# A change to a kernel

A Trainium2 kernel in raw Bass. Each change is traced through the code before it is run; then its result is given, and at the end why.

## The inputs

From the reference program:

~~~python
kernel_name = 'mk_decoder_postln_d1_seqx_r4_e0d5b6'
~~~

The reference program's inputs, by name, type and shape:

~~~text
x: float32 [2, 1024, 256]
ctx_1024: float32 [2, 77, 256]
mask_BxSxS2_ik1: int32 [2, 1024, 77]
L0_attn_Wq: float32 [256, 256]
L0_attn_Wk: float32 [256, 256]
L0_attn_Wv: float32 [256, 256]
L0_xattn_Wq: float32 [256, 256]
L0_xattn_bq: float32 [256]
L0_xattn_Wk: float32 [256, 256]
L0_xattn_bk: float32 [256]
L0_xattn_Wv: float32 [256, 256]
L0_xattn_bv: float32 [256]
L0_xattn_Wo: float32 [256, 256]
L0_xattn_bo: float32 [256]
L0_ffn_Wg: float32 [256, 8]
L0_ffn_bg: float32 [8]
L0_ffn_W1: float32 [8, 256, 512]
L0_ffn_b1: float32 [8, 512]
L0_ffn_W2: float32 [8, 512, 256]
L0_ffn_b2: float32 [8, 256]
L0_ffn_gamma: float32 [256]
L0_ffn_beta: float32 [256]
~~~

## The kernel

This version passes the check below. Parts that the changes do not touch are left out, as marked.

~~~python
from contextlib import ExitStack
import concourse.bass as bass
from concourse import mybir
ALU = mybir.AluOpType
ACT = mybir.ActivationFunctionType
AX_X = mybir.AxisListType.X
F32 = mybir.dt.float32
BF16 = mybir.dt.bfloat16
I32 = mybir.dt.int32
U32 = mybir.dt.uint32
P = 128
B, S, D = 2, 1024, 256
H, HD = 16, 16
SC = 77
NE, F = 8, 512
NT = B * S // P
C2 = D // P
TG = B * S // 512
GH = 4
# ... lines 20 to 26 left out
EPS = 1e-5
# ... lines 28 to 45 left out
KROWS = 98
AHEAD = 6
Q_BLOCKS = ((0, 0, 3), (48, 0, 2), (80, 0, 1))
# ... lines 49 to 55 stand in the diff
HT = NT // 2
# ... lines 57 to 64 stand in the diff
            return ctx.enter_context(nc.sbuf_tensor(name, shape, dt))
        def sem(name):
            return ctx.enter_context(nc.semaphore(name))
        bank = [ctx.enter_context(nc.psum_tensor(f"bank{i}", [P, 512], F32)) for i in range(4, 8)]
        quad = ctx.enter_context(nc.psum_tensor("quad", [P, 4, 512], F32))
        bank = [quad[:, i, :] for i in range(4)] + [b[:, :] for b in bank]
        scratch = {w: nc.dram_tensor(f"{w}_parts", (2 * B, 3, HD, 2 * GH * S), BF16, kind="Internal").ap()
# ... lines 72 to 83 stand in the diff
        wqkv = sb("wqkv", [P, 3, C2, D])
        w_in = {n: wqkv[:, i, :, :] for i, n in enumerate(("wq", "wk", "wv"))}
# ... lines 86 to 94 stand in the diff
        ctxT = context.enter_context(nc.sbuf_tensor("ctxT", [P, C2, B * SC], F32))
        k2T = context.enter_context(nc.sbuf_tensor("k2T", [P, 2, B * SC], F32))
        v2 = context.enter_context(nc.sbuf_tensor("v2", [SC, B, D], F32))
        context.close()
        top = sb("top", [P, NT, 8])
        topi = sb("topi", [P, NT, 8], U32)
        topf = sb("topf", [P, NT, 8])
        pick = sb("pick", [P, 2, NT, NE])
        chosen = sb("chosen", [P, NT, NE], BF16)
        spot = sb("spot", [P, HT, NE])
        spots = sb("spots", [P, 2, HT, NE])
        rowf = sb("rowf", [P, 2, NT])
        rowof = sb("rowof", [P, 2, NT], U32)
        gw = sb("gw", [P, NT, 4])
# ... lines 109 to 120 stand in the diff
        rows = {n: sb(f"{n}_row", [P, D]) for n in ("cbv", "cbo", "gamma", "beta")}
        cbq, cbk = sb("cbq", [P, 2]), sb("cbk", [P, 2])
        wg = sb("wg", [P, C2, NE])
# ... lines 124 to 144 left out
        zeros = sb1("zeros", [P, 512])
# ... lines 146 to 164 left out
        sum2 = sb2("sum2", [P, SR, H])
        inv2 = sb2("inv2", [P, SR, H])
        pT = sb2("pT", [P, 2, VC, 512])
# ... lines 168 to 174 stand in the diff
        hl = sb("hl", [P, 2, FC, P], BF16)
        ysb = sb("ysb", [P, YB, D])
        yg = sb("yg", [P, HT, 2, D])
        b2 = sb("b2", [P, NE, D])
        loaded = {n: sem(n) for n in ("const_loaded", "soon_loaded", "late_loaded")}
        w_loaded = [sem(f"w_loaded{i}") for i in range(3)]
        xT_loaded = [sem(f"xT_loaded{i}") for i in range(TG)]
# ... lines 182 to 199 left out
        s2_ready, s2_taken, s2_max, s2_shifted, p2_exp = map(sem, ("s2_ready", "s2_taken", "s2_max", "s2_shifted", "p2_exp"))
        s2_summed, s2_recip, p2_done, p2_turned, pT_done = map(sem, ("s2_summed", "s2_recip", "p2_done", "p2_turned", "pT_done"))
        o2_ready, o2T_done = sem("o2_ready"), sem("o2T_done")
        y2_ready, y2_done = sem("y2_ready"), sem("y2_done")
        x2_done, x2_turned, x2T_done, xrow_done, xlow_done = map(sem, ("x2_done", "x2_turned", "x2T_done", "xrow_done", "xlow_done"))
        logits_ready, gap_done, gap_exp, stat_done, mom_done = map(sem, ("logits_ready", "gap_done", "gap_exp", "stat_done", "mom_done"))
        pool_chain, xb_done = sem("pool_chain"), sem("xb_done")
# ... lines 207 to 213 left out
        filled, scattered = [sem(f"filled{h}") for h in range(2)], [sem(f"scattered{h}") for h in range(2)]
        chosen_done, ranks_ready, row_done, tab_done = map(sem, ("chosen_done", "ranks_ready", "row_done", "tab_done"))
        xb_loaded = [sem(f"xb_loaded{i}") for i in range(XB)]
        xb_turned, xbT_done = sem("xb_turned"), sem("xbT_done")
# ... lines 218 to 228 stand in the diff
        DIVIDED = ((1,), (1, 2), (), (1,))
        START2 = (2, 3, 5)
        LOGITS = [bank[i][:, 0:4 * NE] for i in (0, 1, 2, 3)]
        RANKS = [bank[3][:, 128 * h:128 * h + (HT + 1) * NE].rearrange("p (n e) -> p n e", e=NE) for h in range(2)]
# ... lines 233 to 244 stand in the diff
            for g in range(TG):
                sp.dma_start(xT[:, :, g * 512:(g + 1) * 512],
                             t["xT"].rearrange("(c p) n -> p c n", p=P)[:, :, g * 512:(g + 1) * 512]).then_inc(xT_loaded[g], 16)
                if g == 0:
                    for i, n in enumerate(("wk", "wv")):
                        sp.dma_start(w_in[n][:, :, :], t[n + "T"].rearrange("(c p) n -> p c n", p=P)).then_inc(w_loaded[i + 1], 16)
                    sp.dma_start(ident[:, :], t["ident"]).then_inc(loaded["const_loaded"], 16)
            def load_late():
# ... lines 253 to 257 left out
                with nc.allow_non_contiguous_dma(reason="the small bias of the experts goes over the partitions"):
                    for dst, src in late:
                        sp.dma_start(dst, src).then_inc(loaded["late_loaded"], 16)
            def store_parts(n):
                g, job = n // 4, n % 4
                w, half, b = "qk"[job // 2], job % 2, g // 2
                sp.wait_ge(parts_done, n + 1)
                for part in range(3):
                    layout = {"q": "d (h j s) -> h j d s", "k": "d (j h s) -> h j d s"}[w]
                    dst = scratch[w][b * 2 + half, part, :, :].rearrange(layout, h=2, s=512)[g % 2]
                    sp.dma_start(dst, parts[:, n % 3, part, :]).then_inc(parts_stored[n % 3], 16)
            def load_group(pair, slot):
                for row, part, n in Q_BLOCKS:
                    src = scratch["q"][bass.ds(pair, 1), part:part + n, :, :].rearrange("o r d (h g s) -> g (o r d) h s", h=2, g=2)[slot]
                    sp.dma_start(qstack[slot][row:row + n * HD, :, :, :].rearrange("p h j s -> p h (j s)"), src).then_inc(stack_loaded[slot], 16)
                for row, part, n in K_BLOCKS:
                    src = scratch["k"][bass.ds(pair, 1), part:part + n, :, :].rearrange("o r d (g s) -> g (o r d) s", g=2)[slot]
                    sp.dma_start(kstack[slot][row:row + n * HD, :, :].rearrange("p j s -> p (j s)"), src).then_inc(stack_loaded[slot], 16)
                sp.dma_start(vslot[slot][:, :, :, :].rearrange("p k j c -> p (k j c)"),
                             v_all[:, bass.ds(pair * 2 + slot, 1), :, :, :].rearrange("p o k j c -> p (o k j c)")).then_inc(vslot_loaded[slot], 16)
            def load_negmax(rows_done, k1):
                slot, half = unit_slot(k1), k1 % 2
                sp.wait_ge(neg_rows, rows_done)
# ... lines 281 to 285 left out
            for i in range(3):
                sp.wait_ge(parts_stored[i], 48 * len(range(i, 8, 3)))
            sp.wait_ge(v_done, 4)
# ... lines 289 to 295 left out
            for i in range(3):
                sp.wait_ge(parts_stored[i], 48 * len(range(i, QK_JOBS, 3)))
            sp.wait_ge(v_done, V_JOBS)
            sp.wait_ge(v2_done, 1)
            sp.wait_ge(v2_zeroed, 1)
            for h, s0, n, c, row in V_RUNS:
                sp.dma_start(vbd[row:row + n, :, :, c, h * HD:(h + 1) * HD].rearrange("p b h d -> p (b h) d"),
                             v2[s0:s0 + n, :, :].rearrange("p b (h d) -> p (b h) d", h=2)[:, :, h * HD:(h + 1) * HD]).then_inc(v2_placed, 16)
            def sp_unit(it, k, last):
# ... lines 305 to 307 left out
                if k % 2 == 1 and not last:
                    sp.wait_ge(probs_used, u * STEPS + (STEPS + PR))
# ... lines 310 to 316 left out
            for k in range(2):
                sp.wait_ge(w_stored[k], NE * 16)
            sp.wait_ge(o_normed, UNITS + 1)
            sp.dma_start(w1[:, :, :, :, :].rearrange("p e h c f -> p (e h c f)"), w1d.rearrange("p e n -> p (e n)")).then_inc(w_loaded_all, 16)
            sp.dma_start(w2[:, :, :, :, :].rearrange("p e h c f -> p (e h c f)"), w2d.rearrange("p e n -> p (e n)")).then_inc(w_loaded_all, 16)
            def load_block(m):
                h, i = m // HB, m % HB
                if i == 0:
# ... lines 325 to 336 stand in the diff
                    else:
                        sp.wait_ge(last_done, n - (NT - 4) + 1)
                    sp.dma_start(out_v[:, n, :], acc[:, n, :]).then_inc(out_stored, 16)
            out_v = t["out"].rearrange("(n p) d -> p n d", p=P)
# ... lines 341 to 357 stand in the diff
            def project(g, between=lambda: None):
                pe.wait_ge(xT_loaded[g], 16)
                for job in range(4):
# ... lines 361 to 422 left out
            pe.wait_ge(loaded["soon_loaded"], 16 * SOON)
# ... lines 424 to 469 left out
            def scores2(n, half):
# ... lines 471 to 480 left out
                if half == 1:
                    mm.then_inc(s2_ready, 1)
# ... lines 483 to 494 left out
            def values2(g):
                pe.wait_ge(pT_done, 12 * g + 12)
                pe.wait_ge(q2_done, min(2 * g + 4, 2 * TG))
                if g:
                    pe.wait_ge(y2_done, 4 * g)
                if g == TG - 1:
                    pe.wait_ge(x2T_done, 2 * (TG - 1))
                for half in range(2):
# ... lines 503 to 505 left out
                    mm.then_inc(o2_ready, 1)
# ... lines 507 to 513 left out
            def turn_x2(g):
                pe.wait_ge(x2_done, g * 4 + 4)
                if g:
                    pe.wait_ge(x2T_done, g * 2)
                else:
                    pe.wait_ge(y2_done, 4 * (TG - 1))
# ... lines 520 to 531 left out
            def rank(g):
                h = g // 2
                pe.wait_ge(chosen_done, g + 1)
                if h:
                    pe.wait_ge(tab_done, h)
                    pe.wait_ge(logits_taken, TG)
# ... lines 538 to 637 left out
            def turn_block(m):
                pe.wait_ge(xb_loaded[m % XB], 16 * (m // XB) + 16)
# ... lines 640 to 646 left out
            def hidden(m):
                h, i = m // HB, m % HB
                pe.wait_ge(tab_done, h + 1)
# ... lines 650 to 665 left out
            def output(m, e):
                pe.wait_ge(hl_done, m + 1)
                if m >= 2:
                    pe.wait_ge(y_done, m - 1)
                elif m == 1:
                    pe.wait_ge(x2T_done, C2 * TG)
# ... lines 672 to 681 left out
            for m in range(BLOCKS):
# ... lines 683 to 687 left out
                if m == 0:
                    pe.wait_ge(y_done, 1)
# ... lines 690 to 696 left out
        def _(dve):
            def split(n):
                hi, mid, low = (parts[:, n % 3, i, :] for i in range(3))
                dve.wait_ge(hi_done, n + 1)
                dve.tensor_tensor(rest[:, n % 2, :], bank[QK_BANK[n]], hi, ALU.subtract).then_inc(rest_done, 1)
# ... lines 702 to 704 left out
                dve.tensor_tensor(low, rest[:, n % 2, :], mid, ALU.subtract).then_inc(parts_done, 1)
# ... lines 706 to 708 left out
            dve.tensor_tensor(v2[:, :, :], bank[7][0:SC, :].rearrange("p (b d) -> p b d", b=B),
                              rows["cbv"][0:SC, :].rearrange("p (o d) -> p o d", o=1).to_broadcast([SC, B, D]), ALU.add).then_inc(v2_done, 1)
            made = [0]
            def constant(ins):
                ins.then_inc(constants_set, 1)
# ... lines 714 to 718 left out
            def reduce_max(u, k, p):
                dve.wait_ge(max_ready, u * 16 + p + 1)
                dve.tensor_reduce(rowmax[:, k % 2, p:p + 1], quad[:, 2 * (p % 2):2 * (p % 2) + 2, :].rearrange("p a n -> p (a n)"),
                                  AX_X, ALU.max).then_inc(max_taken, 1)
            def negate(u, k):
                m, hi, low = rowmax[:, k % 2, :], negparts[:, k % 2, 0:16], negparts[:, k % 2, 16:32]
                dve.wait_ge(max_taken, u * 16 + 18)
                dve.tensor_scalar(hi, m, -1.0, None, ALU.mult).then_inc(neg_hi, 1)
                dve.wait_ge(neg_hi, u + 1)
                dve.scalar_tensor_tensor(low, m, -1.0, hi, ALU.mult, ALU.subtract).then_inc(neg_parts, 1)
# ... lines 729 to 737 left out
            links = [0]
            def mark(ins):
                ins.then_inc(chain, 1)
                links[0] += 1
                return links[0]
            def link(ins):
                dve.wait_ge(chain, mark(ins))
            roots = [0]
            MEAN, VAR, RSTD, T0, T1, ROOT = range(6)
            def start_moments(lo, hi):
                row = [lnv[:, i, lo:hi] for i in range(8)]
                me, ve, mo, vo = (stats[:, lo:hi, i] for i in (1, 2, 4, 5))
                dve.tensor_tensor(row[T1], ve, vo, ALU.add).then_inc(chain, 1)
                dve.tensor_tensor(row[MEAN], me, mo, ALU.add).then_inc(chain, 1)
                links[0] += 2
                link(dve.tensor_tensor(row[T0], me, mo, ALU.subtract))
                dve.tensor_scalar(row[MEAN], row[MEAN], 0.5, None, ALU.mult).then_inc(chain, 1)
                dve.tensor_tensor(row[T0], row[T0], row[T0], ALU.mult).then_inc(chain, 1)
                links[0] += 2
                link(dve.tensor_scalar(row[T1], row[T1], 1.0 / D, EPS, ALU.mult, ALU.add))
                dve.scalar_tensor_tensor(row[VAR], row[T0], 0.25, row[T1], ALU.mult, ALU.add).then_inc(root_wanted, 1)
            def root_moments(lo, hi):
                row = [lnv[:, i, lo:hi] for i in range(8)]
                roots[0] += 1
                dve.wait_ge(root_done, roots[0])
                link(dve.tensor_tensor(row[T0], row[ROOT], row[ROOT], ALU.mult))
                link(dve.scalar_tensor_tensor(row[T0], row[T0], -0.5, row[VAR], ALU.mult, ALU.mult))
                link(dve.scalar_tensor_tensor(row[RSTD], row[T0], 1.5, row[ROOT], ALU.add, ALU.mult))
            def moments(lo, hi):
                start_moments(lo, hi)
                root_moments(lo, hi)
# ... lines 769 to 783 left out
            def norm_x1(g):
# ... lines 785 to 787 left out
                for i in range(4):
                    n = g * 4 + i
                    dve.tensor_scalar(x1[:, i, :], xres[:, n, :], lnv[:, MEAN, n:n + 1], lnv[:, RSTD, n:n + 1],
                                      ALU.subtract, ALU.mult).then_inc(x1_done, 1)
            def take(n):
                dve.wait_ge(s2_ready, n + 1)
# ... lines 794 to 800 left out
                dve.tensor_reduce(max2[:, n % SR, :], sc2[:, n % SR, :, :], AX_X, ALU.max).then_inc(s2_max, 1)
            def sum_probs(n):
                dve.wait_ge(p2_exp, n + 1)
                dve.tensor_reduce(sum2[:, n % SR, :], sc2[:, n % SR, :, :], AX_X, ALU.add).then_inc(s2_summed, 1)
                dve.wait_ge(s2_summed, n + 1)
                dve.reciprocal(inv2[:, n % SR, :], sum2[:, n % SR, :]).then_inc(s2_recip, 1)
            def residual2(g):
                dve.wait_ge(x1b_done, 4 * g + 4)
                for i in range(5):
                    n = 4 * g + i
                    if i < 4:
                        dve.wait_ge(y2_ready, (n | 1) + 1)
                        dve.tensor_tensor(xres[:, n, :], bank[6 + i // 2][:, (i % 2) * D:(i % 2 + 1) * D], xres[:, n, :], ALU.add).then_inc(y2_done, 1)
# ... lines 814 to 817 left out
            def norm_x2(g):
                for n in range(4 * g, 4 * g + 4):
                    dve.tensor_scalar(xres[:, n, :], xres[:, n, :], lnv[:, MEAN, n:n + 1], lnv[:, RSTD, n:n + 1],
                                      ALU.subtract, ALU.mult).then_inc(x2_done, 1)
            def top_two(g):
                tiles = slice(4 * g, 4 * g + 4)
                dve.wait_ge(logits_ready, g + 1)
                dve.tensor_tensor(logits[:, tiles, :], LOGITS[g].rearrange("p (n e) -> p n e", e=NE),
                                  bg[:, :].rearrange("p (o e) -> p o e", o=1).to_broadcast([P, 4, NE]), ALU.add).then_inc(logits_taken, 1)
# ... lines 827 to 833 left out
                link(dve.tensor_copy(topf[:, tiles, :], topi[:, tiles, :]))
                for j in range(2):
                    pk = dve.tensor_tensor(pick[:, j, tiles, :], iota[:, 0:NE].rearrange("p (o e) -> p o e", o=1).to_broadcast([P, 4, NE]),
# ... lines 837 to 842 stand in the diff
                total = RANKS[h][:, HT, :]
                dve.wait_ge(ranks_ready, 2 * h + 2)
                link(dve.tensor_tensor(fill[:, :, :], total.rearrange("p (e o) -> p e o", o=1).to_broadcast([P, NE, 8]),
                                       efull[:, :].rearrange("p (o j) -> p o j", o=1).to_broadcast([P, NE, 8]), ALU.is_gt))
                link(dve.tensor_reduce(count, fill[:, :, :], AX_X, ALU.add))
                link(dve.tensor_tensor(fill[:, :, :], upto[:, :, :], count.rearrange("p (o e) -> p o e", o=1).to_broadcast([P, NE, NE]), ALU.mult))
                link(dve.tensor_reduce(ends, fill[:, :, :], AX_X, ALU.add))
                link(dve.tensor_tensor(starts, ends, count, ALU.subtract))
                link(dve.scalar_tensor_tensor(spot[:, :, :], starts.rearrange("p (o e) -> p o e", o=1).to_broadcast([P, HT, NE]), float(P),
                                              RANKS[h][:, 0:HT, :], ALU.mult, ALU.add))
                for j in range(2):
                    ml = dve.tensor_tensor(spots[:, j, :, :], pick[:, j, tiles, :], spot[:, :, :], ALU.mult)
                link(ml)
                link(dve.tensor_reduce(rowf[:, :, tiles], spots[:, :, :, :], AX_X, ALU.add))
# ... lines 857 to 864 stand in the diff
                dve.wait_ge(gap_exp, h + 1)
                link(dve.tensor_scalar(gw[:, tiles, 3], gw[:, tiles, 1], 1.0, None, ALU.add))
                link(dve.reciprocal(gw[:, tiles, 2], gw[:, tiles, 3]))
                link(dve.tensor_tensor(gw[:, tiles, 3], gw[:, tiles, 1], gw[:, tiles, 2], ALU.mult))
            def low_x2(g):
# ... lines 870 to 875 stand in the diff
                    dve.wait_ge(y_ready, m - 1)
                dve.tensor_copy(hh[:, m % 2, :, :], hid[:, m % 2, :, :]).then_inc(hh_done, 1)
                dve.wait_ge(hh_done, m + 1)
                dve.tensor_tensor(hl[:, m % 2, :, :], hid[:, m % 2, :, :], hh[:, m % 2, :, :], ALU.subtract).then_inc(hl_done, 1)
            def keep_y(m):
                h, i = m // HB, m % HB
                e = dve.value_load(tab[0:1, h, i:i + 1], min_val=0, max_val=NE - 1)
# ... lines 883 to 885 left out
                if m >= YB:
                    dve.wait_ge(ys_stored[m % YB], 16 * (m // YB))
                dve.tensor_tensor(ysb[:, m % YB, :], bank[Y_BANK[m % 2]][:, 0:D],
                                  b2[:, bass.ds(e, 1), :].rearrange("p o d -> p (o d)"), ALU.add).then_inc(y_done, 1)
# ... lines 890 to 903 stand in the diff
                    for p in range(AHEAD, 16):
                        reduce_max(u + 1, k + 1, p)
                    negate(u + 1, k + 1)
# ... lines 907 to 926 left out
                dve.reciprocal(rden[:, :].rearrange("p (q j) -> p q j", q=4), sums[:, :, :, HD]).then_inc(o_recip, 1)
# ... lines 928 to 930 left out
                dve.tensor_tensor(dst, sums[:, :, :, 0:HD], inv, ALU.mult).then_inc(o_normed, 1)
# ... lines 932 to 936 left out
            for n in range(NT):
# ... lines 938 to 963 left out
                if g == TG - 1 and i > 1:
                    top_two(i - 2)
                if g == TG - 1 and i < 3:
                    low_x2(i)
            place(0)
            bn = residual2(TG - 1)
            link(bn)
            moments(NT - 4, NT)
# ... lines 972 to 1003 stand in the diff
                if m == 1:
                    low_x2(TG - 1)
                    top_two(TG - 1)
# ... lines 1007 to 1010 left out
                for g in range(2):
                    if m == MIX[g]:
# ... lines 1013 to 1023 stand in the diff
            def high(n):
                act.wait_ge(qk_ready, n + 1)
# ... lines 1026 to 1028 left out
            def keep_values(m):
                act.wait_ge(v_ready, m + 1)
                g, pair = m // 2, m % 2
                for i in range(2):
                    tile = 4 * g + 2 * pair + i
                    b, kt = tile // KT, tile % KT
                    cp = act.activation(v_all[:, b * NG:(b + 1) * NG, kt, :, 0:HD],
                                        bank[V_BANK[m]][:, i * D:(i + 1) * D].rearrange("p (g j d) -> p g j d", g=NG, d=HD), ACT.Copy)
# ... lines 1037 to 1043 stand in the diff
            soon += [(rows[n][:, :], t[n].rearrange("(o n) -> o n", o=1).to_broadcast([P, D])) for n in ("cbv", "cbo", "gamma", "beta")]
            assert len(soon) == SOON
            with nc.allow_non_contiguous_dma(reason="small bias vectors go over the partitions"):
                for dst, src in soon:
                    act.dma_start(dst, src).then_inc(loaded["soon_loaded"], 16)
            act.wait_ge(v_zeroed, 2)
            for g in range(TG):
# ... lines 1051 to 1067 left out
            def keep_turned(n):
                g, i = n // 4, n % 4
                if i == 0 and g:
                    act.wait_ge(o2_ready, 2 * g)
# ... lines 1072 to 1086 left out
            def keep_q2(g):
                for half in range(2):
                    act.wait_ge(q2_ready, g * 2 + half + 1)
                    if g:
                        act.wait_ge(s2_ready, g * 4)
                    act.activation(q2T[:, half, :], bank[Q2_BANK[g] + half], ACT.Identity, bias=cbq[:, half:half + 1]).then_inc(q2_done, 1)
            def keep_o2(g):
                for half in range(2):
                    act.wait_ge(o2_ready, g * 2 + half + 1)
# ... lines 1096 to 1098 left out
            def keep_x2(g):
# ... lines 1100 to 1104 left out
                for n in range(4 * g, 4 * g + 4):
                    act.activation(xrow[:, n, 0:D], xres[:, n, :], ACT.Copy).then_inc(xrow_done, 1)
# ... lines 1107 to 1148 left out
            def relu(m):
                h, i = m // HB, m % HB
                act.wait_ge(tab_done, h + 1)
                e = act.value_load(tab[0:1, h, i:i + 1], min_val=0, max_val=NE - 1)
# ... lines 1153 to 1155 left out
                for fc in range(FC):
                    act.activation(hid[:, m % 2, fc, :], bank[m % 3][:, fc * P:(fc + 1) * P], ACT.Relu, bias=b1[:, bass.ds(e, 1), fc]).then_inc(hid_done, 1)
            def exp_gap(h):
# ... lines 1159 to 1165 stand in the diff
            for m in range(3):
                keep_block(m)
            for m in range(BLOCKS):
                relu(m)
                if m == 1:
                    keep_x2(TG - 1)
                if m + 3 < BLOCKS:
                    keep_block(m + 3)
                if m == 4:
                    exp_gap(1)
# ... lines 1176 to 1181 stand in the diff
            pool.memset(v_all[:, :, :, :, HD:HD + 1], 1.0).then_inc(v_zeroed, 1)
            pool.wait_ge(v_zeroed, 1)
            pool.memset(v_all[:, :, :, :, HD + 1:VW], 0.0).then_inc(v_zeroed, 1)
# ... lines 1185 to 1188 left out
            pool.memset(zeros[:, :], 0.0).then_inc(zeros_set, 1)
# ... lines 1190 to 1203 left out
            def step(ins):
                ins.then_inc(mask_step, 1)
# ... lines 1206 to 1215 left out
            step(pool.tensor_scalar(cap[:, :, :], cap[:, :, :], NO_CAP, MASKED, ALU.add, ALU.add))
            pool.wait_ge(k2_done, 1)
            for b in range(B):
                for half in range(2):
                    step(pool.tensor_tensor(kbd[:, b, half, :, :],
                                            k2T[:, half, b * SC:(b + 1) * SC].rearrange("p (o s) -> p o s", o=1).to_broadcast([P, 8, SC]),
                                            block8[:, :].rearrange("p (h o) -> p h o", o=1).to_broadcast([P, 8, SC]), ALU.mult))
            assert count[0] == MASK_STEPS
# ... lines 1224 to 1230 stand in the diff
                raw, two, src, dst = WEIGHTS[k]
                pool.dma_start(raw[:, :].rearrange("p (c f) -> p c f", c=src.shape[2]), src[e]).then_inc(w_fetched[k], 16)
            def split_weights(e, k):
                raw, two, src, dst = WEIGHTS[k]
# ... lines 1235 to 1238 left out
                pool.tensor_copy(two[:, 0, :], raw[:, :]).then_inc(w_split, 1)
                pool.wait_ge(w_split, 2 * m + 1)
                pool.tensor_tensor(two[:, 1, :], raw[:, :], two[:, 0, :], ALU.subtract).then_inc(w_split, 1)
                pool.wait_ge(w_split, 2 * m + 2)
                pool.dma_start(dst[:, e, :], two[:, :, :].rearrange("p h n -> p (h n)")).then_inc(w_stored[k], 16)
# ... lines 1244 to 1248 left out
            for e in range(NE):
                fill_sorted(e // FILLS, e % FILLS)
                for k in range(2):
                    split_weights(e, k)
                    if e + 1 < NE:
                        fetch_weights(e + 1, k)
            for h in range(2):
                pool.wait_ge(filled[h], 16 * FILLS)
            def root(k, lo, hi):
                pool.wait_ge(root_wanted, k)
                pool.tensor_tensor(lnv[:, 5, lo:hi], lnv[:, 1, lo:hi], power[:, lo:hi], ALU.pow).then_inc(root_done, 1)
            def add_bias2(n):
                pool.wait_ge(x1_done, n // 4 * 4 + 4)
                pool.tensor_tensor(xres[:, n, :], x1[:, n % 4, :], rows["cbo"][:, :], ALU.add).then_inc(x1b_done, 1)
            def over_heads(v):
                return v.rearrange("p (h o) -> p h o", o=1).to_broadcast([P, H, SC])
            def shift(n):
                pool.wait_ge(s2_max, n + 1)
                sc = sc2[:, n % SR, :, :]
                pool.tensor_tensor(sc, sc, over_heads(max2[:, n % SR, :]), ALU.subtract).then_inc(s2_shifted, 1)
            def divide(n):
                pool.wait_ge(s2_recip, n + 1)
                sc = sc2[:, n % SR, :, :]
                pool.tensor_tensor(sc, sc, over_heads(inv2[:, n % SR, :]), ALU.mult).then_inc(p2_done, 1)
# ... lines 1273 to 1280 left out
            for n in range(NT):
# ... lines 1282 to 1289 left out
                if n in NORM2:
                    j = NORM2.index(n)
                    root(3 + j, 4 * j, 4 * j + 4)
                if n + 4 < NT:
                    add_bias2(n + 4)
            def scatter(g):
                h = g // 2
                pool.wait_ge(row_done, h + 1)
                for n in range(4 * g, 4 * g + 4):
# ... lines 1299 to 1362 stand in the diff
    from concourse.bass_utils import run_bass_kernel_spmd as run
    x = np.ascontiguousarray(inputs["x"]).reshape(B * S, D)
    def a(name):
        return np.ascontiguousarray(inputs[name])
    arrays = {
        "ctxT": np.ascontiguousarray(a("ctx_1024").reshape(B * SC, D).T), "mask": a("mask_BxSxS2_ik1").reshape(B * S, SC),
# ... lines 1369 to 1372 left out
        "x": x, "xT": np.ascontiguousarray(x.T),
        "wqT": np.ascontiguousarray(np.asarray(inputs["L0_attn_Wq"]).T),
        "wkT": np.ascontiguousarray(np.asarray(inputs["L0_attn_Wk"]).T),
        "wvT": np.ascontiguousarray(np.asarray(inputs["L0_attn_Wv"]).T),
# ... lines 1377 to 1382 stand in the diff
    t = {n: nc.dram_tensor(f"in_{n}", a.shape, mybir.dt.from_np(a.dtype), kind="ExternalInput").ap() for n, a in arrays.items()}
    t["out"] = nc.dram_tensor("out_y", (B * S, D), F32, kind="ExternalOutput").ap()
    build(nc, t)
    r = run(nc, [{f"in_{n}": a for n, a in arrays.items()}], core_ids=[0])
    return r.results[0]["out_y"].reshape(B, S, D)
~~~

## The check

Each version is built for the chip and then run in the instruction-level simulator with its race detector on. The run must end, and the outputs must be finite and agree with the reference within bounds. A version can fail by a data race, a semaphore race, a deadlock, NaN or inf, wrong values, a read of memory that it has not written, or a refusal by the build. The simulator fills memory that was never written with NaN and refuses most reads of bytes that still belong to an earlier tile.

## Change 1, to the kernel above

~~~diff
--- before.py
+++ after.py
@@ -49,7 +49,7 @@
 K_BLOCKS = ((0, 0, 1), (16, 0, 1), (32, 0, 1), (48, 1, 1), (64, 1, 1), (80, 2, 1))
 EC = 17
 MASK_STEPS = 9
-SOON = 13
+SOON = 14
 LATE = 6
 LOADS = len(Q_BLOCKS) + len(K_BLOCKS)
 FC = F // P
@@ -57,8 +57,9 @@
 HB = (2 * S + NE * (P - 1)) // P
 XROWS = HB * P
 FILLS = 4
-XB, YB = 8, 3
+XB, YB = 8, 6
 LEAD = 6
+XW = 2 * D + 4
 def build(nc, t):
     with ExitStack() as ctx:
         def sb(name, shape, dt=F32):
@@ -72,12 +73,13 @@
                    for w in "qk"}
         w1d = nc.dram_tensor("w1_split", (P, NE, 2 * C2 * F), BF16, kind="Internal").ap()
         w2d = nc.dram_tensor("w2_split", (P, NE, 2 * FC * D), BF16, kind="Internal").ap()
-        xs = [nc.dram_tensor(f"x_sorted{h}", (XROWS, 2 * D), BF16, kind="Internal").ap() for h in range(2)]
-        ys = [nc.dram_tensor(f"y_sorted{h}", (HB * P, D), F32, kind="Internal").ap() for h in range(2)]
+        xs = [nc.dram_tensor(f"x_sorted{h}", (XROWS, XW), BF16, kind="Internal").ap() for h in range(2)]
+        ys = [nc.dram_tensor(f"y_tokens{h}", (2 + 2 * S, D), F32, kind="Internal").ap() for h in range(2)]
         ident = sb("ident", [P, P])
         ident16 = sb("ident16", [P, P], BF16)
         block8 = sb("block8", [P, 8])
         iota = sb("iota", [P, HB])
+        slots = sb("slots", [P, NT])
         before = sb("before", [P, P])
         before16 = sb("before16", [P, P], BF16)
         ones16 = sb("ones16", [P, P], BF16)
@@ -86,9 +88,11 @@
         w_in.update({n: sb(n, [P, C2, D]) for n in ("cwq", "cwk", "cwv", "cwo")})
         x2T = wqkv[:, 0:2, :, :].rearrange("p a c d -> p (a c d)").rearrange("p (c q) -> p c q", c=C2)
         xres = sb("xres", [P, NT, D])
-        attn = sb("attn", [P, 4, 4, 4, GH * HD])
-        acc = attn[:, :, :, :, :].rearrange("p a k q c -> p (a k q c)").rearrange("p (n d) -> p n d", d=D)
-        xrow = attn[:, :, :, :, :].rearrange("p a k q c -> p (a k q c)").bitcast(BF16).rearrange("p (n d) -> p n d", d=2 * D)
+        attn_all = sb("attn_all", [P, NT * (XW // 2)])
+        attn = attn_all[:, 0:NT * D].rearrange("p (a k q c) -> p a k q c", a=4, k=4, q=4)
+        acc = attn_all[:, 0:NT * D].rearrange("p (n d) -> p n d", d=D)
+        xrow = attn_all[:, :].bitcast(BF16).rearrange("p (n d) -> p n d", d=XW)
+        tag = attn_all[:, :].rearrange("p (n d) -> p n d", d=XW // 2)[:, :, D:D + 2]
         stats = sb("stats", [P, NT, 6])
         lnv = sb("lnv", [P, 8, NT])
         context = ctx.enter_context(ExitStack())
@@ -109,12 +113,15 @@
         fill = sb("fill", [P, NE, 8])
         blocks = sb("blocks", [P, 3, NE])
         past = sb("past", [P, HB, NE - 1])
-        table = sb("table", [P, HB])
+        table = sb("table", [P, 2, HB])
+        dest = sb("dest", [P, XB], U32)
         tab = sb("tab", [P, 2, HB], I32)
         efull = sb("efull", [P, NE])
         upto = sb("upto", [P, NE, NE])
         kbd = sb("kbd", [P, B, 2, 8, SC])
         vbd = sb("vbd", [P, B, 2, VC, P])
+        xbeta = [kbd[:, :, :, :, :].rearrange("p b h e s -> p (b h e s)"), vbd[:, :, :, :, :].rearrange("p b h c q -> p (b h c q)")]
+        xbeta = [v[:, 0:HT * D].rearrange("p (n d) -> p n d", d=D) for v in xbeta]
         cap = sb("cap", [P, NT, SC])
         maski = cap[:, :, :].bitcast(I32)
         power = sb("power", [P, NT])
@@ -168,7 +175,8 @@
         o2T = sb2("o2T", [P, 2, 512])
         logits = sb2("logits", [P, NT, NE])
         second.close()
-        xb = sb("xb", [P, XB, 2 * D], BF16)
+        xb = sb("xb", [P, XB, XW], BF16)
+        xtag = xb[:, :, :].bitcast(F32)[:, :, D:D + 2]
         xbT = sb("xbT", [P, 3, 4, P], BF16)
         hid = sb("hid", [P, 2, FC, P])
         hh = sb("hh", [P, 2, FC, P], BF16)
@@ -218,11 +226,11 @@
         h_ready, hid_done, hh_done, hl_done = map(sem, ("h_ready", "hid_done", "hh_done", "hl_done"))
         y_ready, y_done = sem("y_ready"), sem("y_done")
         ys_stored = [sem(f"ys_stored{i}") for i in range(YB)]
-        yg_loaded = [sem(f"yg_loaded{i}") for i in range(HT)]
+        yg_loaded = [sem(f"yg_loaded{i}") for i in range(HT // 2)]
+        dest_done = sem("dest_done")
         mixed = sem("mixed")
         block = ctx.enter_context(nc.Block())
         ORDER = [(0, 0), (0, 1), (1, 0), (1, 1), (0, 2), (0, 3), (1, 2), (1, 3)]
-        MOMENTS = [o for o in ORDER if o[1] < TG - 1]
         EARLY = [(0, p) for p in range(16)] + [(1, p) for p in range(AHEAD)]
         EARLY = [EARLY[2 * i:2 * i + 2] for i in range(8)] + [[e] for e in EARLY[16:20]] + [EARLY[20:]]
         X1_BANK, Q2_BANK = [0, 6, 6, 6], [2, 6, 6, 6]
@@ -233,12 +241,19 @@
         Y_BANK = (6, 7)
         NORM2 = (5, 8, 12)
         BLOCKS = 2 * HB
-        MIX, FIRST, LAST, SHOWN = (HB + 6, HB + 8), (HB + 10, HB + 12), (HB + 14, HB + 15), (HB + 17, HB + 18)
+        MIX, FIRST, LAST = (HB + 5, HB + 7), (HB + 8, HB + 10), (HB + 11, HB + 13)
+        SHOWN, FETCHED = (HB + 19, HB + 21), HB + 9
         QK_JOBS, V_JOBS = 4 * TG, 2 * TG
         QK_BANK = [4 + n % 2 for n in range(QK_JOBS)]
         V_BANK = [6 + m % 2 for m in range(V_JOBS)]
         def unit_slot(k):
             return (k // 2) % 2
+        def await_outputs(eng, h):
+            for i in range(YB):
+                eng.wait_ge(ys_stored[i], 16 * len(range(i, (h + 1) * HB, YB)))
+        def load_outputs(eng, h, i):
+            src = ys[h][2 + 4 * P * i:2 + 4 * P * (i + 1), :].rearrange("(n p j) d -> p n (j d)", n=2, j=2)
+            eng.dma_start(yg[:, 2 * i:2 * i + 2, :, :].rearrange("p n j d -> p n (j d)"), src).then_inc(yg_loaded[i], 16)
         @block.sync
         def _(sp):
             sp.dma_start(w_in["wq"][:, :, :], t["wqT"].rearrange("(c p) n -> p c n", p=P)).then_inc(w_loaded[0], 16)
@@ -325,12 +340,9 @@
                     sp.wait_ge(scattered[h], 16 * 2 * HT)
                 if m >= XB:
                     sp.wait_ge(xb_turned, m - XB + 1)
+                    sp.wait_ge(dest_done, m - XB + 1)
                 sp.dma_start(xb[:, m % XB, :], xs[h][i * P:(i + 1) * P, :]).then_inc(xb_loaded[m % XB], 16)
-            def store_block(m):
-                h, i = m // HB, m % HB
-                sp.wait_ge(y_done, m + 1)
-                sp.dma_start(ys[h][i * P:(i + 1) * P, :], ysb[:, m % YB, :]).then_inc(ys_stored[m % YB], 16)
-            def store_tiles(g, k):
+            def store_tiles(g):
                 for n in range(4 * g, 4 * g + 4):
                     if g < TG - 1:
                         sp.wait_ge(out_done, n + 1)
@@ -341,17 +353,20 @@
             sp.wait_ge(y2_ready, NT)
             sp.wait_ge(o2T_done, 2 * TG)
             sp.dma_start(b2[:, :, :].rearrange("p e d -> p (e d)"), t["b2"].rearrange("(o e) d -> o (e d)", o=1).to_broadcast([P, NE * D])).then_inc(b2_loaded, 16)
-            for m in range(LEAD):
+            for m in range(BLOCKS):
                 load_block(m)
-            for m in range(BLOCKS):
-                if m + LEAD < BLOCKS:
-                    load_block(m + LEAD)
-                store_block(m)
-                for g in range(2):
-                    if m == SHOWN[g]:
-                        store_tiles(g, m)
-            store_tiles(2, 0)
-            store_tiles(3, 0)
+                if m == FETCHED:
+                    await_outputs(sp, 0)
+                    for i in range(HT // 2):
+                        load_outputs(sp, 0, i)
+                if m in SHOWN:
+                    store_tiles(SHOWN.index(m))
+            await_outputs(sp, 1)
+            sp.wait_ge(mixed, 2)
+            for i in range(HT // 4):
+                load_outputs(sp, 1, i)
+            store_tiles(2)
+            store_tiles(3)
             sp.wait_ge(out_stored, 16 * NT)
         @block.tensor
         def _(pe):
@@ -837,6 +852,8 @@
                                            topf[:, tiles, j:j + 1].to_broadcast([P, 4, NE]), ALU.is_equal)
                 link(pk)
                 dve.tensor_tensor(chosen[:, tiles, :], pick[:, 0, tiles, :], pick[:, 1, tiles, :], ALU.add).then_inc(chosen_done, 1)
+                dve.tensor_copy(tag[:, tiles, 0], slots[:, tiles])
+                dve.tensor_copy(tag[:, tiles, 1], topf[:, tiles, 0])
             def place(h):
                 tiles = slice(HT * h, HT * h + HT)
                 count, ends, starts = (blocks[:, i, :] for i in range(3))
@@ -857,8 +874,8 @@
                 dve.tensor_copy(rowof[:, :, tiles], rowf[:, :, tiles]).then_inc(row_done, 1)
                 link(dve.tensor_tensor(past[:, :, :], ends[:, 0:NE - 1].rearrange("p (o e) -> p o e", o=1).to_broadcast([P, HB, NE - 1]),
                                        iota[:, 0:HB].rearrange("p (i o) -> p i o", o=1).to_broadcast([P, HB, NE - 1]), ALU.is_le))
-                link(dve.tensor_reduce(table[:, :], past[:, :, :], AX_X, ALU.add))
-                dve.tensor_copy(tab[:, h, :], table[:, :]).then_inc(tab_done, 1)
+                link(dve.tensor_reduce(table[:, h, :], past[:, :, :], AX_X, ALU.add))
+                dve.tensor_copy(tab[:, h, :], table[:, h, :]).then_inc(tab_done, 1)
                 dve.tensor_tensor(gw[:, tiles, 0], top[:, tiles, 1], top[:, tiles, 0], ALU.subtract).then_inc(gap_done, 1)
             def weigh(h):
                 tiles = slice(HT * h, HT * h + HT)
@@ -870,6 +887,11 @@
                 for n in range(4 * g, 4 * g + 4):
                     dve.wait_ge(xrow_done, n + 1)
                     dve.tensor_tensor(xrow[:, n, D:2 * D], xres[:, n, :], xrow[:, n, 0:D], ALU.subtract).then_inc(xlow_done, 1)
+            def send_rows(m):
+                h, i, r = m // HB, m % HB, m % XB
+                dve.wait_ge(xb_loaded[r], 16 * (m // XB) + 16)
+                dve.scalar_tensor_tensor(dest[:, r:r + 1], xtag[:, r, 1:2], table[:, h, i:i + 1], xtag[:, r, 0:1],
+                                         ALU.not_equal, ALU.add).then_inc(dest_done, 1)
             def split_hidden(m):
                 dve.wait_ge(hid_done, FC * m + FC)
                 if m >= 2:
@@ -890,14 +912,14 @@
             def mix(g):
                 h = g // 2
                 for n in range(4 * g, 4 * g + 4):
-                    dve.wait_ge(yg_loaded[n % HT], 32 * h + 32)
+                    dve.wait_ge(yg_loaded[n % HT // 2], 16 * h + 16)
                     ins = dve.scalar_tensor_tensor(acc[:, n, :], yg[:, n % HT, 0, :], gw[:, n, 2:3], xres[:, n, :], ALU.mult, ALU.add)
                 link(ins)
                 for n in range(4 * g, 4 * g + 4):
                     ins = dve.scalar_tensor_tensor(acc[:, n, :], yg[:, n % HT, 1, :], gw[:, n, 3:4], acc[:, n, :], ALU.mult, ALU.add)
                 ins.then_inc(mixed, 1)
                 dve.wait_ge(mixed, g + 1)
-                group_stats(g)
+                group_stats(0, g)
             def unit(it, k, last):
                 u = it * 4 + k
                 if not (last and k == 3):
@@ -972,32 +994,33 @@
             norm_x2(TG - 1)
             top_two(TG - 2)
             weigh(0)
-            def group_stats(g):
+            def group_stats(k, g):
                 for n in range(4 * g, 4 * g + 4):
                     dve.bn_stats(stats[:, n, :], acc[:, n, :]).then_inc(stat_done, 1)
-            def await_moments(k, g):
-                if g < TG - 1:
-                    dve.wait_ge(mom_done, MOMENTS.index((k, g)) + 1)
-                else:
-                    dve.wait_ge(stat_done, 4 * ORDER.index((k, g)) + 4)
-                    moments(4 * g, 4 * g + 4)
+                dve.wait_ge(stat_done, 4 * ORDER.index((k, g)) + 4)
+                start_moments(4 * g, 4 * g + 4)
             def first_norm(g):
-                await_moments(0, g)
+                root_moments(4 * g, 4 * g + 4)
                 dve.wait_ge(xb_done, g + 1)
                 tiles = range(4 * g, 4 * g + 4)
                 for n in tiles:
                     ins = dve.scalar_tensor_tensor(acc[:, n, :], acc[:, n, :], lnv[:, MEAN, n:n + 1], rows["gamma"][:, :], ALU.subtract, ALU.mult)
                 link(ins)
                 for n in tiles:
-                    ins = dve.scalar_tensor_tensor(acc[:, n, :], acc[:, n, :], lnv[:, RSTD, n:n + 1], xres[:, n, :], ALU.mult, ALU.add)
+                    ins = dve.scalar_tensor_tensor(acc[:, n, :], acc[:, n, :], lnv[:, RSTD, n:n + 1], xbeta[n // HT][:, n % HT, :], ALU.mult, ALU.add)
                 link(ins)
-                group_stats(g)
+                group_stats(1, g)
+            def last_moments(g):
+                lo, hi = 4 * g, 4 * g + 4
+                root_moments(lo, hi)
+                dve.scalar_tensor_tensor(lnv[:, 6, lo:hi], lnv[:, MEAN, lo:hi], -1.0, lnv[:, RSTD, lo:hi], ALU.mult, ALU.mult).then_inc(mom_done, 1)
             def last_norm(g):
-                await_moments(1, g)
+                root_moments(4 * g, 4 * g + 4)
                 for n in range(4 * g, 4 * g + 4):
                     dve.tensor_scalar(acc[:, n, :], acc[:, n, :], lnv[:, MEAN, n:n + 1], lnv[:, RSTD, n:n + 1],
                                       ALU.subtract, ALU.mult).then_inc(last_done, 1)
             for m in range(BLOCKS):
+                send_rows(m)
                 split_hidden(m)
                 if m:
                     keep_y(m - 1)
@@ -1013,11 +1036,14 @@
                         mix(g)
                     if m == FIRST[g]:
                         first_norm(g)
+                    if m == LAST[g]:
+                        last_moments(g)
             keep_y(BLOCKS - 1)
             for g in (2, 3):
                 mix(g)
             for g in (2, 3):
                 first_norm(g)
+            last_moments(2)
             last_norm(TG - 1)
         @block.scalar
         def _(act):
@@ -1037,7 +1063,7 @@
                 cp.then_inc(v_done, 1)
             soon = [(w_in[n][:, :, :], t[n].rearrange("(c p) n -> p c n", p=P)) for n in ("cwk", "cwv")]
             soon += [(ctxT[:, :, :], t["ctxT"].rearrange("(c p) n -> p c n", p=P)),
-                     (block8[:, :], t["block8"]), (iota[:, :], t["iota"]),
+                     (block8[:, :], t["block8"]), (iota[:, :], t["iota"]), (slots[:, :], t["slots"]),
                      (cbq[:, :], t["cbq"].rearrange("(h p) -> p h", p=P)), (cbk[:, :], t["cbk"].rearrange("(h p) -> p h", p=P)),
                      (wg[:, :, :], t["wg"].rearrange("(c p) n -> p c n", p=P)),
                      (bg[:, :], t["bg"].rearrange("(o n) -> o n", o=1).to_broadcast([P, NE]))]
@@ -1159,7 +1185,7 @@
                 act.wait_ge(gap_done, h + 1)
                 act.activation(gw[:, HT * h:HT * h + HT, 1], gw[:, HT * h:HT * h + HT, 0], ACT.Exp).then_inc(gap_exp, 1)
             def finish_tiles(g):
-                act.wait_ge(mom_done, MOMENTS.index((1, g)) + 1)
+                act.wait_ge(mom_done, g + 1)
                 for n in range(4 * g, 4 * g + 4):
                     act.activation(acc[:, n, :], acc[:, n, :], ACT.Identity, bias=lnv[:, 6, n:n + 1], scale=lnv[:, 2, n:n + 1]).then_inc(out_done, 1)
             exp_gap(0)
@@ -1176,6 +1202,10 @@
                 for g in range(2):
                     if m == LAST[g]:
                         finish_tiles(g)
+            await_outputs(act, 1)
+            act.wait_ge(mixed, 2)
+            for i in range(HT // 4, HT // 2):
+                load_outputs(act, 1, i)
             finish_tiles(2)
         @block.gpsimd
         def _(pool):
@@ -1224,7 +1254,7 @@
             def fill_sorted(h, i):
                 lo, hi = i * HB // FILLS, (i + 1) * HB // FILLS
                 pool.dma_start(xs[h].rearrange("(p r) c -> p r c", p=P)[:, lo:hi, :],
-                               zeros[:, :].bitcast(BF16)[:, 0:2 * D].rearrange("p (o c) -> p o c", o=1).to_broadcast([P, hi - lo, 2 * D])).then_inc(filled[h], 16)
+                               zeros[:, :].bitcast(BF16)[:, 0:XW].rearrange("p (o c) -> p o c", o=1).to_broadcast([P, hi - lo, XW])).then_inc(filled[h], 16)
             WEIGHTS = ((w1raw, w1two, t["w1"].rearrange("e (c p) f -> e p c f", p=P), w1d),
                        (w2raw, w2two, t["w2"].rearrange("e (c p) f -> e p c f", p=P), w2d))
             def fetch_weights(e, k):
@@ -1299,64 +1329,32 @@
                     pool.wait_ge(xlow_done, n + 1)
                     for j in range(2):
                         pool.indirect_dma_start(xs[h], bass.IndirectOffsetOnAxis(ap=rowof[:, j, n:n + 1], axis=0), xrow[:, n, :], None).then_inc(scattered[h], 16)
-            def gather(h):
-                for i in range(YB):
-                    pool.wait_ge(ys_stored[i], 16 * len(range(i, (h + 1) * HB, YB)))
-                for i in range(HT):
-                    n = HT * h + i
-                    if h and i % 4 == 0:
-                        pool.wait_ge(mixed, i // 4 + 1)
-                    for j in range(2):
-                        pool.indirect_dma_start(yg[:, i, j, :], None, ys[h], bass.IndirectOffsetOnAxis(ap=rowof[:, j, n:n + 1], axis=0)).then_inc(yg_loaded[i], 16)
+            def send_block(m):
+                h = m // HB
+                pool.wait_ge(y_done, m + 1)
+                pool.indirect_dma_start(ys[h], bass.IndirectOffsetOnAxis(ap=dest[:, m % XB:m % XB + 1], axis=0), ysb[:, m % YB, :], None).then_inc(ys_stored[m % YB], 16)
             def add_beta(g):
-                pool.wait_ge(mixed, g + 1)
-                pool.tensor_tensor(xres[:, 4 * g:4 * g + 4, :], xres[:, 4 * g:4 * g + 4, :],
+                pool.wait_ge(x2_done, 4 * g + 4)
+                pool.wait_ge(s2_ready, NT)
+                pool.wait_ge(o2_ready, 2 * TG)
+                own = slice(4 * (g % 2), 4 * (g % 2) + 4)
+                pool.tensor_tensor(xbeta[g // 2][:, own, :], xres[:, 4 * g:4 * g + 4, :],
                                    rows["beta"][:, :].rearrange("p (o d) -> p o d", o=1).to_broadcast([P, 4, D]), ALU.add).then_inc(xb_done, 1)
             for g in range(2):
                 scatter(g)
             root(6, NT - 4, NT)
-            for g in (2, 3):
-                scatter(g)
-            gather(0)
-            links = [0]
-            def link(ins):
-                ins.then_inc(pool_chain, 1)
-                links[0] += 1
-                pool.wait_ge(pool_chain, links[0])
-            def moments(k, g):
-                lo, hi = 4 * g, 4 * g + 4
-                mean, var, rstd, a, b, root_ = (lnv[:, i, lo:hi] for i in range(6))
-                me, ve, mo, vo = (stats[:, lo:hi, i] for i in (1, 2, 4, 5))
-                pool.wait_ge(stat_done, 4 * ORDER.index((k, g)) + 4)
-                link(pool.tensor_tensor(mean, me, mo, ALU.add))
-                link(pool.tensor_tensor(a, me, mo, ALU.subtract))
-                link(pool.tensor_tensor(b, ve, vo, ALU.add))
-                link(pool.tensor_scalar(mean, mean, 0.5, None, ALU.mult))
-                link(pool.tensor_tensor(a, a, a, ALU.mult))
-                link(pool.tensor_scalar(b, b, 1.0 / D, EPS, ALU.mult, ALU.add))
-                link(pool.tensor_scalar(a, a, 0.25, None, ALU.mult))
-                link(pool.tensor_tensor(var, a, b, ALU.add))
-                link(pool.tensor_tensor(root_, var, power[:, lo:hi], ALU.pow))
-                link(pool.tensor_tensor(a, root_, root_, ALU.mult))
-                link(pool.tensor_tensor(a, a, var, ALU.mult))
-                link(pool.tensor_scalar(a, a, -0.5, 1.5, ALU.mult, ALU.add))
-                rs = pool.tensor_tensor(rstd, a, root_, ALU.mult)
-                if k == 0:
-                    rs.then_inc(mom_done, 1)
-                else:
-                    link(rs)
-                    link(pool.tensor_tensor(a, mean, rstd, ALU.mult))
-                    pool.tensor_scalar(lnv[:, 6, lo:hi], a, -1.0, None, ALU.mult).then_inc(mom_done, 1)
-            for k, g in MOMENTS:
-                if (k, g) == (0, 2):
-                    gather(1)
-                if (k, g) == (1, TG - 2):
-                    root(7, NT - 4, NT)
-                    add_beta(3)
-                moments(k, g)
-                if k == 0:
-                    add_beta(g)
-            root(8, NT - 4, NT)
+            for m in range(BLOCKS):
+                send_block(m)
+                if m in (4, 6):
+                    scatter(2 + (m - 4) // 2)
+                if m in (9, 11, 13, 15):
+                    add_beta((m - 9) // 2)
+                for g in range(2):
+                    for k, at in enumerate((MIX, FIRST)):
+                        if m == at[g] - 1:
+                            root(7 + ORDER.index((k, g)), 4 * g, 4 * g + 4)
+            for k, g in ORDER[4:]:
+                root(7 + ORDER.index((k, g)), 4 * g, 4 * g + 4)
 def kernel(**inputs):
     import numpy as np
     import concourse.bacc as bacc
@@ -1377,6 +1375,7 @@
         "ident": np.eye(P, dtype=np.float32),
         "block8": np.repeat(np.eye(8, dtype=np.float32), HD, axis=0),
         "iota": np.tile(np.arange(HB, dtype=np.float32), (P, 1)),
+        "slots": np.arange(NT * P, dtype=np.float32).reshape(NT, P).T % S * 2 + 2,
         "before": np.triu(np.ones((P, P), np.float32), 1),
     }
     nc = bacc.Bacc("TRN2", target_bir_lowering=False, num_devices=1)
~~~

### Trace

1. Diff in order.
   - Constants: SOON 14, YB 6, XW = 516.
   - `xs` rows become 516 bf16. `ys` becomes 2+2S token rows.
   - `slots`, `table[P,2,HB]`, `dest` and `xtag` are new. `attn_all` is 16*258 words; `attn`, `acc`, `xrow` and `tag` are views of it.
   - `xbeta` aliases `kbd` and `vbd`.
   - `yg_loaded` has 4 entries. `dest_done` is new. MOMENTS goes, and the MIX..FETCHED schedule moves.
   - SP loads blocks and fetches outputs. DVE writes tags, runs `send_rows`, splits its moments and computes `last_moments`. ACT loads half the late outputs. Pool does `send_block`, `scatter`, `add_beta` and roots, and loses `gather` and `moments`.
   - Host: a `slots` array.

2. Does SOON match? cwk, cwv, ctxT, block8, iota, slots, cbq, cbk, wg and bg make 10, and four rows make 14. The assert holds.

3. Values of `dest`. HB = 3064//128 = 23, BLOCKS = 46. `slots[p,n] = (128n+p) % 1024 * 2 + 2`. `dest = (tag1 != table[h,i]) + slot`, so the first expert's copy goes to the even row and the second's to the next. A filler row of `xs` is zero (`zeros` viewed as bf16 has 1024 columns, 516 are used), which gives row 0 or 1. `load_outputs` starts at row 2: i=3 reads 1538..2049, and `ys` has 2050 rows. The layout `(n p j)` gives token 256i+128n+p with copy j, matching. Every token has two copies, so all rows read are written. Are integers exact? The values are below 2^24. `scalar_tensor_tensor` takes a [P,1] fp32 scalar and SBUF inputs, and its U32 output is the same kind of conversion as `rowof`. The `xtag` stride is 1032 bytes, a multiple of 4, so the word view is aligned.

4. Are the tags written before the scatter? `top_two(g)` writes words 256..257 of each 258-word `xrow`; `xrow[:, n, 0:D]` and `D:2*D` cover words 0..255. `topf` is waited on by its link. `slots` comes with the same soon batch as `iota`, which `top_two` also reads; the DVE wait for that batch is left out. Pool's `scatter` waits for `row_done`, raised by a later DVE instruction in `place(h)`; VectorE's queue is strict FIFO, and that instruction follows several linked waits. `top_two(0)` and `(1)` precede `place(0)`. The line of `place(1)` is left out.

5. `acc` has stride 256 and `xrow` 258: is a row still to be scattered overwritten? `acc[0..7]` covers [0,2048), `xrow` 8 starts at 2064, and tiles 0..7 were scattered before their blocks were loaded (`scattered[0]` at 256). `acc[8..]` touches `xrow` 7 onwards, and `mix(2)` needs half 1's outputs, hence `scattered[1]`. Closed. Against `attn`: `xrow` 4..7 reaches 2064, eight words into each of two heads' space at the start of a=2. `turn_x2(0)` already waits `y2_done` 12, and that point is past the first attention of tiles up to 11. The exact attn readers are left out.

6. Reuse of `xb` and `dest`. SP reloads slot m%8 after `xb_turned` and `dest_done` reach m-7, so both readers are finished. `dest[m%8]` is rewritten by `send_rows(m)`; has DMA m-8 read it? In trip m-1 DVE ran `keep_y(m-2)`, which waits `ys_stored[(m-2)%6]` >= 16*((m-2)//6), the completion of block m-8. For m=8: `keep_y(6)` waits `ys_stored[0]` >= 16, block 0. For m=45: `keep_y(43)` waits `ys_stored[1]` >= 112, block 37. That closes exactly. Pool's read of `dest` follows `y_done` m+1, raised later on DVE than `send_rows(m)`.

7. Half-0 outputs. SP at m=32 loads block 32 (needs 25 turned and `dest_done` 25), then `await_outputs(sp,0)` waits 64 on slots 0..4 and 48 on slot 5: 5*4+3 = 23 blocks. Each slot's DMAs are chained by `keep_y`, so mixed increments cannot satisfy a wait. `mix(0)` at DVE trip 28 waits `yg_loaded`; DVE has already passed trip 24, and Pool has sent blocks up to 22 with no wait on that mix. No cycle.

8. Roots. DVE raises `root_wanted` 7 in trip 28, 8 in 30, 9 in 31 and 10 in 33, then 11..14 in ORDER. Pool takes root 7 after `send_block(27)`, whose `y_done` 28 comes from `keep_y(27)` earlier in trip 28. Root 8 follows block 29, root 9 block 30 and root 10 block 32, each with its `keep_y` before the mix or norm in the same trip. `root_moments` counts 7, 8 (`first_norm` 0, 1), 9, 10 (`last_moments`), 11, 12, 13, 14: the same order. `stat_done` targets 4, 8, 12, 16 follow DVE order.

9. `finish_tiles(0)` on ACT trip 34 waits `mom_done` 1, from DVE trip 34, after `relu(34)` was issued. `lnv` row 6 reads RSTD behind a link. SP stores at 42 and 44, later. No cycle.

10. Half-1 scatters: Pool after blocks 4 and 6. DVE can run to `keep_y(10)` before needing block 4's successors, so `place(1)`, which ACT's `exp_gap(1)` in trip 4 also needs, gets reached. SP needs `scattered[1]` only at block 23.

11. `xbeta`: 2048 words. `kbd` has 2464, and `vbd` has 512*VC; 8*77 = 616 rows need VC of 5, giving 2560. Writes wait `s2_ready` 16 (the last score matmul) and `o2_ready` 8 (the last value matmul), then `xb_done` guards the DVE read. `xres` stays unmodified for `mix`. Removing the old `mixed` wait in `add_beta` is therefore sound.

12. Late outputs: both SP and ACT wait for all half-1 `ys_stored` and `mixed` 2, so `yg` is free. Entries 0,1 are SP's and 2,3 are ACT's; each reaches 32.

13. Could rows 0 and 1 of `ys` be a fault? Several `send_block` DMAs in flight, and rows in one DMA, write them unordered. The Trainium skill's DMA page says that with a repeated scatter index one writer's data lands; nothing reads those rows, so values are safe. Whether the detector compares data-dependent rows of indirect writes is not settled by the printed lines; the old scatters to `xs` were unordered too, but with distinct rows. A residual risk remains.

14. Space: `attn_all` +128, `xb` +64, `ysb` +3072, `slots` 64, `table` 92 and `dest` 32 bytes, about 3.4 KiB. The total cannot be formed here.

15. Forecast: no certain fault found. The riskiest new access is the rewrite of `dest`, closed by `dve.wait_ge(ys_stored[m % YB], 16 * (m // YB))`. The dump rows are the main doubt for a race, then space. A pass is expected.

Verdict before the run: it passes the check (chance of passing: 75 in 100).

### Result

The version failed with a data race.

~~~text
RaceCondition: Single-core race (core 0)
WRITE(y_tokens0) without proper synchronization with prior op WRITE(y_tokens0) that updates ys_stored2 to 16, but this WRITE only waited on ys_stored2 >= 0. Both are SDMA packets (numbered per (queue, engine) ring, over the whole run, in the order their producers registered them): prior is packets on SWDGE queue 0 (qPoolDynamic) engines 6,7,8,9,10,11,12,13,14,15 (#58 on engine 0); current is packets on SWDGE queue 0 (qPoolDynamic) engines 1,2,3,4,5,6,7,8,9,10,11,12,13,14,15 (#59 on engine 0): the two DMAs spray these bytes over their engines differently (or the simulator does not know which en [cut]
Prior Instruction I-17265 :  PL DMACopy out=[dt.float32@y_tokens0_set:[[256, 2050], [1, 256]]] in=[dt.float32@ysb_set+512:[[1536, 128], [1, 256]], dt.uint32@dest_set+2:[[8, 128], [1, 1]], R[Pool_last_index_17263]] queue=qPoolDynamic mode=Copy oob_is_err=True cce_op=AluOpType.bypass single_packet=False ant_dge_precooked=False  update:S[ys_stored2]+=16
Current Instruction I-17269 :  PL DMACopy out=[dt.float32@y_tokens0_set:[[256, 2050], [1, 256]]] in=[dt.float32@ysb_set+768:[[1536, 128], [1, 256]], dt.uint32@dest_set+3:[[8, 128], [1, 1]], R[Pool_last_index_17267]] queue=qPoolDynamic mode=Copy oob_is_err=True cce_op=AluOpType.bypass single_packet=False ant_dge_precooked=False  update:S[ys_stored3]+=16
~~~

## Trying a fix

Step 13 of the trace names the fault. On `y_tokens0`, the prior DMA reads `dest_set+2` and updates `ys_stored2`; the current one reads `dest_set+3`, updates `ys_stored3` and waited on `ys_stored2 >= 0`. The engine text is cut. Filler rows need destinations that no DMA in flight shares.

~~~diff
--- before.py
+++ after.py
@@ -75,5 +75,5 @@
         w2d = nc.dram_tensor("w2_split", (P, NE, 2 * FC * D), BF16, kind="Internal").ap()
         xs = [nc.dram_tensor(f"x_sorted{h}", (XROWS, XW), BF16, kind="Internal").ap() for h in range(2)]
-        ys = [nc.dram_tensor(f"y_tokens{h}", (2 + 2 * S, D), F32, kind="Internal").ap() for h in range(2)]
+        ys = [nc.dram_tensor(f"y_tokens{h}", (2 + 4 * S, D), F32, kind="Internal").ap() for h in range(2)]
         ident = sb("ident", [P, P])
         ident16 = sb("ident16", [P, P], BF16)
@@ -116,4 +116,5 @@
         table = sb("table", [P, 2, HB])
         dest = sb("dest", [P, XB], U32)
+        destf = sb("destf", [P, XB])
         tab = sb("tab", [P, 2, HB], I32)
         efull = sb("efull", [P, NE])
@@ -253,5 +254,6 @@
                 eng.wait_ge(ys_stored[i], 16 * len(range(i, (h + 1) * HB, YB)))
         def load_outputs(eng, h, i):
-            src = ys[h][2 + 4 * P * i:2 + 4 * P * (i + 1), :].rearrange("(n p j) d -> p n (j d)", n=2, j=2)
+            first = 2 + 2 * S + 4 * P * i
+            src = ys[h][first:first + 4 * P, :].rearrange("(n p j) d -> p n (j d)", n=2, j=2)
             eng.dma_start(yg[:, 2 * i:2 * i + 2, :, :].rearrange("p n j d -> p n (j d)"), src).then_inc(yg_loaded[i], 16)
         @block.sync
@@ -853,5 +855,5 @@
                 link(pk)
                 dve.tensor_tensor(chosen[:, tiles, :], pick[:, 0, tiles, :], pick[:, 1, tiles, :], ALU.add).then_inc(chosen_done, 1)
-                dve.tensor_copy(tag[:, tiles, 0], slots[:, tiles])
+                dve.tensor_scalar(tag[:, tiles, 0], slots[:, tiles], float(2 * S), None, ALU.add)
                 dve.tensor_copy(tag[:, tiles, 1], topf[:, tiles, 0])
             def place(h):
@@ -891,6 +893,7 @@
                 h, i, r = m // HB, m % HB, m % XB
                 dve.wait_ge(xb_loaded[r], 16 * (m // XB) + 16)
-                dve.scalar_tensor_tensor(dest[:, r:r + 1], xtag[:, r, 1:2], table[:, h, i:i + 1], xtag[:, r, 0:1],
-                                         ALU.not_equal, ALU.add).then_inc(dest_done, 1)
+                link(dve.scalar_tensor_tensor(destf[:, r:r + 1], xtag[:, r, 1:2], table[:, h, i:i + 1], xtag[:, r, 0:1],
+                                              ALU.not_equal, ALU.add))
+                dve.tensor_tensor(dest[:, r:r + 1], destf[:, r:r + 1], slots[:, r:r + 1], ALU.max).then_inc(dest_done, 1)
             def split_hidden(m):
                 dve.wait_ge(hid_done, FC * m + FC)
~~~

Real rows move to 2050..4097. A filler's 0 or 1 becomes `slots[p, m % 8]`, an even row in 2..2048, distinct over eight blocks. Block m-8 has landed before block m goes out, because `keep_y(m - 2)` waits for it. The maximum leaves real rows alone, and the link orders `destf`. Only 32 bytes per partition are added. Later code has never been reached by the check, so a hidden second fault is the main risk. Chance of passing: 77 in 100.

The patched version passed the check.

The pass confirms that repeated filler destinations were the fault, since the patch puts no new wait between two sends. It cures the fault: no two sends in flight share a row of `ys[h]`, and no row repeats within one send. Each `ys` tensor gains 2048 rows, and each block gains one VectorE instruction and a chained wait. The overlap of sends stays. The patched version was not run on a chip.

## Why change 1 failed

The deciding rule is the check's: two DMA writes to the same bytes need an order, even when both go out on one queue and nothing reads the bytes. The Trainium skill's DMA page gives the same ordering rule for two such writes, in that sharing a queue or engine is no substitute for waiting on the first DMA's completion semaphore.

Before the change, `store_block` wrote `ys[h][i * P:(i + 1) * P, :]`, so every block had rows of its own and needed no order against its neighbours.

On a chip. `load_outputs` started at row 2, so rows 0 and 1 were never read: only the checker objects. No chip run shows it.

The trace in hindsight. Step 13 reached the place but left it open as a residual risk, and step 15 still forecast a pass. "nothing reads those rows, so values are safe" is true of the values but does not answer the race. The same step's comparison with the old `xs` scatters conceded that those had "distinct rows", which is exactly the missing protection. Step 3 had already derived row 0 or 1 for fillers. Following that through two consecutive `send_block` calls whose blocks both hold fillers for the same one of those rows (row 0 in blocks of expert 0, row 1 in all others), with only `y_done` waited, gives the race before any run.

Step 5 misstates the overlap: 8 * 258 = 2064 is 16 words past 2048, all within the first 64-column piece of a=2, not eight words in each of two heads' space.

The recounts in steps 6, 7, 8, 11 and 14 hold. Step 6 also carries the patched version: the completion of block m-8 before block m is sent is what lets `slots[:, r]` serve as filler rows again after eight blocks.

To carry over. When a scatter sends padding rows to a shared dump row, check whether two scatters can be in flight together. Unordered writes to the same bytes fail this check even if nothing reads them, so give the padding rows destinations that no scatter in flight shares, or order the scatters.
